# A change to a kernel

A Trainium2 kernel in raw Bass. Each change is traced through the code before it is run; then its result is given, and at the end why.

## The inputs

From the reference program:

~~~python
kernel_name = 'mk_pixart_seq_d4_seqx_r4_d05e4d'
~~~

The reference program's inputs, by name, type and shape:

~~~text
x: float32 [2, 1024, 256]
ctx_1024: float32 [2, 64, 256]
cond_1024: float32 [2, 256]
L0_xcond_Wq: float32 [256, 256]
L0_xcond_bq: float32 [256]
L0_xcond_Wkv: float32 [256, 512]
L0_xcond_bkv: float32 [512]
L0_xcond_Wp: float32 [256, 256]
L0_xcond_bp: float32 [256]
L0_xcond_Wss_q: float32 [256, 512]
L0_xcond_bss_q: float32 [512]
L0_xcond_Wss_kv: float32 [256, 512]
L0_xcond_bss_kv: float32 [512]
L1_xcond_ln_gamma: float32 [256]
L1_xcond_ln_beta: float32 [256]
L1_xcond_Wq: float32 [256, 256]
L1_xcond_Wk: float32 [256, 256]
L1_xcond_Wv: float32 [256, 256]
L1_xcond_router_W: float32 [768, 3]
L1_xcond_router_b: float32 [3]
L1_xcond_e_w1: float32 [3, 768, 512]
L1_xcond_e_b1: float32 [3, 512]
L1_xcond_e_w2: float32 [3, 512, 256]
L1_xcond_e_b2: float32 [3, 256]
L1_xcond_gate_w1: float32 [768, 256]
L1_xcond_gate_b1: float32 [256]
L1_xcond_gate_w2: float32 [256, 256]
L1_xcond_gate_b2: float32 [256]
L1_xcond_out_w: float32 [256, 256]
L1_xcond_out_b: float32 [256]
L2_xcond_W_mod: float32 [256, 1536]
L2_xcond_b_mod: float32 [1536]
L2_xcond_W_qkv: float32 [256, 768]
L2_xcond_b_qkv: float32 [768]
L2_xcond_W_proj: float32 [256, 256]
L2_xcond_b_proj: float32 [256]
L2_xcond_W_qc: float32 [256, 256]
L2_xcond_b_qc: float32 [256]
L2_xcond_W_kvc: float32 [256, 512]
L2_xcond_b_kvc: float32 [512]
L2_xcond_W_cproj: float32 [256, 256]
L2_xcond_b_cproj: float32 [256]
L2_xcond_W_mlp1: float32 [256, 1024]
L2_xcond_b_mlp1: float32 [1024]
L2_xcond_W_mlp2: float32 [1024, 256]
L2_xcond_b_mlp2: float32 [256]
L3_xcond_w_ada: float32 [256, 2304]
L3_xcond_b_ada: float32 [2304]
L3_xcond_w_qkv: float32 [256, 768]
L3_xcond_b_qkv: float32 [768]
L3_xcond_w_so: float32 [256, 256]
L3_xcond_b_so: float32 [256]
L3_xcond_w_q: float32 [256, 256]
L3_xcond_b_q: float32 [256]
L3_xcond_w_kv: float32 [256, 512]
L3_xcond_b_kv: float32 [512]
L3_xcond_w_co: float32 [256, 256]
L3_xcond_b_co: float32 [256]
L3_xcond_w_m1: float32 [256, 2048]
L3_xcond_b_m1: float32 [2048]
L3_xcond_w_m2: float32 [1024, 256]
L3_xcond_b_m2: float32 [256]
~~~

## The kernel

This version passes the check below. Parts that the changes do not touch are left out, as marked.

~~~python
from contextlib import ExitStack
import numpy as np
import concourse.bass as bass
import concourse.mybir as mybir
F32 = mybir.dt.float32
F32R = mybir.dt.float32r
ALU = mybir.AluOpType
ACT = mybir.ActivationFunctionType
X = mybir.AxisListType.X
P = 128
D = 256
KC = D // P
B = 2
L = 1024
T = L // P
NB = 2
TB = T // NB
BLK = TB * P
H = 16
HD = D // H
HC = P // HD
S = 64
SHIFT = 64
E = 3
RH = 512
MC = E * RH // P
HID = 1024
NC_HID = HID // P
TOPK = 16
VS = HD + 1
QK_SCALE = float(HD) ** -0.5
# ... lines 32 to 36 left out
M3_SH_SA, M3_SC_SA, M3_G_SA, M3_SH_CA, M3_SC_CA, M3_G_CA, M3_SH_ML, M3_SC_ML, M3_G_ML = range(20, 38, 2)
N_MOD = 38
M_BG = 38
# ... lines 40 to 42 left out
N_MC = 62
C_BQ0, C_BP0, C_BK0, C_GAMMA, C_BETA, C_GB2, C_OUTB = range(62, 76, 2)
C_BQ2, C_BK2, C_BQC, C_BKC, C_BCP, C_BM1 = 76, 78, 80, 82, 84, 86
C_BQ3, C_BK3, C_BQ3C, C_BK3C, C_BM13 = 94, 96, 98, 100, 102
C_COND, C_B2 = 118, 122
N_COL = 128
N_LN, N_Q, N_RES = 8, 3, 8
N_HT = 2 * N_LN + 2
NP = H // 2
N_RING = 2 + H * T + NP
# ... lines 53 to 59 left out
N_UNIT = T * KC
N_CU = NB * KC
# ... lines 62 to 70 left out
def build(nc, out, g):
    es = ExitStack()
    with es:
        base = (nc.sbuf_base + 63) // 64 * 64
        top = [base]
        def at(name, shape, dt, offset):
            return nc.alloc_sbuf_tensor_at(name, shape, dt, offset=offset)
        def keep(name, shape, dt=F32):
            size = int(np.prod(shape[1:])) * 4
            o = top[0]
            top[0] = o + (size + 31) // 32 * 32
            return at(name, shape, dt, o)
# ... lines 83 to 86 left out
        def sem(name):
            return es.enter_context(nc.semaphore(name))
        ident = keep("ident", [P, P])
        head_mask = keep("head_mask", [P, HC])
        ones_ctx = keep("ones_ctx", [P, 32])
        ones_win = keep("ones_win", [P, 2, 32])
        ones_pair = keep("ones_pair", [P, 2 * HD])
# ... lines 94 to 99 stand in the diff
        vb3 = keep("vb3", [P, D])
        rb = keep("rb", [P, E])
        colT = keep("colT", [P, N_COL])
        mod2 = keep("mod2", [P, B, N_MC])
        kT2 = keep("kT2", [P, 3, KC, B, S])
# ... lines 105 to 109 left out
        mod = keep("mod", [P, N_MC])
# ... lines 111 to 118 left out
        hT = keep("hT", [P, NB, KC, BLK])
# ... lines 120 to 124 left out
        mx = keep("mx", [P, 2, H])
# ... lines 126 to 133 left out
        RA = region(40 * 1024 + 64)
        RC1 = region(34 * 1024)
        RC2 = region(24 * 1024)
        RF = region(48 * 1024)
        assert top[0] <= nc.sbuf_usable_end, (top[0], nc.sbuf_usable_end)
        K1 = 1024
# ... lines 140 to 150 left out
        (wproj, wqc, wcp, wm1, wm2, wqkv3, wso, wq3, wco), e1 = weights(RC1, [
            ("wproj", [P, KC, D]), ("wqc", [P, KC, D]), ("wcp", [P, KC, D]), ("wm1", [P, KC, HID]),
            ("wm2", [P, NC_HID, D]), ("wqkv3", [P, KC, 3 * D]), ("wso", [P, KC, D]), ("wq3", [P, KC, D]),
            ("wco", [P, KC, D])])
        assert e1 <= RC2
        (w3a, w3b), e2 = weights(RC2, [("w3a", [P, KC, 2 * HID]), ("w3b", [P, NC_HID, D])])
# ... lines 157 to 173 left out
        qT = at("qT", [P, NB, KC, BLK], F32, RF + 8 * K1)
        oT = at("oT", [P, NB, KC, BLK], F32, RF + 8 * K1)
# ... lines 176 to 180 left out
        ctxT = at("ctxT", [P, 2, 4, BLK], F32, RF + 24 * K1)
        maxT = at("maxT", [P, NB, BLK], F32, RF + 42 * K1)
        m8 = at("m8", [P, 2, H, TOPK], F32, RF + 22 * K1)
        prob = at("prob", [P, 2, 1024], F32, RF + 24 * K1)
        probT = at("probT", [P, 2, HC, P], F32, RF + 32 * K1)
# ... lines 186 to 192 stand in the diff
        gT = at("gT", [P, NB, KC, BLK], F32, RC2 + 12 * K1)
        g1 = [at("g1_0", [P, KC, BLK], F32, RC2 + 20 * K1), at("g1_1", [P, KC, BLK], F32, RF + 24 * K1)]
        p1 = at("p1", [P, NB, TB, 2, S], F32, RF + 24 * K1)
        pT = at("pT", [E, NB, BLK], F32, RF + 28 * K1)
        p_bc = at("p_bc", [P, NB, E, BLK], F32, RF + 32 * K1)
# ... lines 198 to 220 left out
        w3b_hi = [at("w3b_hi0", [P, NC_HID // 2, D], F32R, RC1), at("w3b_hi1", [P, NC_HID // 2, D], F32R, RC1 + 22 * K1)]
        w3b_lo = at("w3b_lo", [P, NC_HID, D], F32R, RC2 + 16 * K1)
        hs3 = [at("hs3_0", [P, KC, BLK], F32R, RF + 44 * K1), at("hs3_1", [P, KC, BLK], F32R, RF + 32 * K1)]
        prod_lo = [at("prod_lo0", [P, 4, BLK], F32R, RA), at("prod_lo1", [P, 4, BLK], F32R, RF + 16 * K1)]
        prod_hi = [at("prod_hi0", [P, 4, BLK], F32R, RA + 8 * K1), at("prod_hi1", [P, 4, BLK], F32R, RF + 24 * K1)]
# ... lines 226 to 232 stand in the diff
        ra_ld, rc2_ld, out_stored = sem("ra_ld"), sem("rc2_ld"), [sem("out_stored0"), sem("out_stored1")]
        x_ld = [sem("x_ld0"), sem("x_ld1")]
        set_pe, set_act, set_dve, set_pool = sem("set_pe"), sem("set_act"), sem("set_dve"), sem("set_pool")
        mrow_done, mrow_copied = sem("mrow_done"), sem("mrow_copied")
        dve_step, ctx_var, ctx_rstd = sem("dve_step"), sem("ctx_var"), sem("ctx_rstd")
        begun = sem("begun")
        ve_ready, rstd_ready, xhat_ready = sem("ve_ready"), sem("rstd_ready"), sem("xhat_ready")
        ln_turned, hT_ready = sem("ln_turned"), sem("hT_ready")
        q_done, qT_ready = sem("q_done"), sem("qT_ready")
        kblk_ready, kpair_ready, cm_ready, cm_read, cm_turned, maxT_ready, cs_ready, cs_exp, csum_done, cpv_done, co_ready = (sem(n) for n in (
            "kblk_ready", "kpair_ready", "cm_ready", "cm_read", "cm_turned", "maxT_ready", "cs_ready", "cs_exp", "csum_done", "cpv_done", "co_ready"))
        ts_ready, ts_read, top_marked, top_sub, top_exp, top_ready, tp_turned, tpT_ready, tpv_done, to_ready, to_turned, toT_ready = (sem(n) for n in (
            "ts_ready", "ts_read", "top_marked", "top_sub", "top_exp", "top_ready", "tp_turned", "tpT_ready", "tpv_done", "to_ready", "to_turned", "toT_ready"))
        y_done, yT_ready, y_turned, x_final = sem("y_done"), sem("yT_ready"), sem("y_turned"), sem("x_final")
# ... lines 247 to 254 left out
        ot_turned, passed = sem("ot_turned"), sem("passed")
        fill_ld, spread_ld, mrow_ld = sem("fill_ld"), [sem(f"spread_ld{i}") for i in range(4)], [sem("mrow_ld0"), sem("mrow_ld1")]
        h1_done, h1_act, h1_ready, w2_done = (sem(n) for n in (
            "h1_done", "h1_act", "h1_ready", "w2_done"))
        h2_done, h2_ready, w22_done = sem("h2_done"), sem("h2_ready"), sem("w22_done")
        h3_done, h3_read, w32_done = sem("h3_done"), sem("h3_read"), sem("w32_done")
        w3_hi, w3_split, hs3_hi, hs3_lo, h3_hi = sem("w3_hi"), sem("w3_split"), sem("hs3_hi"), [sem("hs3_lo0"), sem("hs3_lo1")], sem("h3_hi")
        prod_pool, prod_dve, lo_pool, lo_dve = sem("prod_pool"), sem("prod_dve"), sem("lo_pool"), sem("lo_dve")
        v_done, v_ready, v2_clear = sem("v_done"), sem("v_ready"), sem("v2_clear")
        ring_ready, ring_read, hi_ready, lo_ready, full_done, full_ready = (sem(n) for n in (
            "ring_ready", "ring_read", "hi_ready", "lo_ready", "full_done", "full_ready"))
        st_ready, st_read, pv2_done, acc_read, mt_ready = (sem(n) for n in (
            "st_ready", "st_read", "pv2_done", "acc_read", "mt_ready"))
# ... lines 268 to 275 stand in the diff
        vectors = ("L0_xcond_bss_q", "L0_xcond_bss_kv", "L2_xcond_b_mod", "L3_xcond_b_ada", "L2_xcond_b_proj",
                   "L2_xcond_b_mlp2", "L3_xcond_b_so", "L3_xcond_b_co", "L3_xcond_b_m2", "L1_xcond_e_b1",
                   "L1_xcond_gate_b1", "L0_xcond_bq", "L0_xcond_bp", "L0_xcond_bkv", "L1_xcond_ln_gamma",
# ... lines 279 to 372 left out
        def _(pe):
            def linear(bank, w, m, src, each=None):
                for c in range(KC):
                    if each is not None:
                        pe.wait_ge(each[0], each[1] + c + 1)
                    ins = pe.matmul(ps[:, bank, :], w[:, c, m * P:(m + 1) * P], src[:, c, :],
                                    start=c == 0, stop=c == KC - 1)
                return ins
# ... lines 381 to 464 left out
            pe.wait_ge(set_dve, 7)
            with pe.Fori(0, B) as b:
                def keep_busy(bank, times):
                    for _ in range(times):
                        pe.matmul(ps[:, bank, :], filler[:, 0:P], filler[:, :], start=True, stop=True)
                def ln(i, k, bank=None):
                    bank = 4 * k if bank is None else bank
                    for t in range(TB):
                        pe.wait_ge(xhat_ready, b * 2 * N_LN * TB + (2 * i + k) * TB + t + 1)
# ... lines 474 to 482 stand in the diff
                        if o_wait is not None:
                            pe.wait_ge(*o_wait)
                        linear(bank, w, 0, src[:, k], each).then_inc(y_done, 1)
                        linear(bank + 1, w, 1, src[:, k]).then_inc(y_done, 1)
                    else:
                        bank = 4 * k if bank is None else bank
                        for c in range(KC):
                            if not whole or c == 0:
                                pe.wait_ge(yT_ready, b * 4 * N_RES + 2 * (2 * i + k) + (KC if whole else c + 1))
                            for t in range(TB):
                                ins = pe.transpose(ps[:, bank + t // 2, t % 2 * D + c * P:t % 2 * D + (c + 1) * P],
                                                   yT[:, k, c, t * P:(t + 1) * P], ident[:, :])
                                if c == KC - 1 and t % 2:
                                    ins.then_inc(y_turned, 1)
                def context_attention(i, norm, col, wq, step, w):
                    t0, h0, u0 = b * T + T // 2 * i, b * 2 * NB + NB * i, b * 2 * N_CU + N_CU * i
                    def token_scores(j):
                        if j % 2:
                            pe.wait_ge(cm_read, t0 + j)
                        for t in range(2 * j, 2 * j + 2):
                            for c in range(KC):
                                for r in range(4):
                                    rows, o = slice(32 * r, 32 * r + 32), t % 2 * D + c * P
# ... lines 506 to 513 left out
                    def key_scores(u):
# ... lines 515 to 519 left out
                        for r in range(4):
                            rows = slice(32 * r, 32 * r + 32)
# ... lines 522 to 524 left out
                        for r in range(4):
                            rows = slice(32 * r, 32 * r + 32)
# ... lines 527 to 864 left out
                for k in range(NB):
                    for m in range(NC_HID + 2):
# ... lines 867 to 876 left out
                        if k == 0 and m == 5:
                            ln(4, 1, bank=6)
                        if k == 1 and m == 4:
# ... lines 880 to 925 stand in the diff
                        for odd in range(2):
# ... lines 927 to 951 stand in the diff
                        pe.wait_ge(qT_ready, b * 2 * N_Q + 4 + t // TB + 1)
                    if t == 0:
                        pe.wait_ge(kblk_ready, b + 1)
                    else:
                        pe.wait_ge(ts_read, t0 + t)
                    for c in range(KC):
                        ins = pe.matmul(ps[:, c, :], qT[:, t // TB, c, t % TB * P:(t % TB + 1) * P],
                                        kblk[:, c, :, :].rearrange("p h s -> p (h s)"), start=True, stop=True)
# ... lines 960 to 968 stand in the diff
                            pe.wait_ge(to_ready, t0 + t)
                        for j in range(4):
                            ins = pe.transpose(ps[:, 2 + half, j * P:(j + 1) * P], prob3[:, t % 3, (4 * half + j) * P:(4 * half + j + 1) * P], ident[:, :])
# ... lines 972 to 1006 left out
                def down(n):
# ... lines 1008 to 1012 left out
                    hi = w3b_hi[m // 4][:, m % 4]
                    for j in range(KC):
                        cols = slice(j * P, (j + 1) * P)
                        for i, (w, part) in enumerate(((hi[:, cols], prod_hi), (w3b_lo[:, m, cols], prod_hi), (hi[:, cols], prod_lo))):
# ... lines 1017 to 1036 stand in the diff
                residual(6, 0, False, wco, (toT_ready, t0 + TB), bank=6)
                top_scores(6)
                residual(6, 0, True, bank=4)
# ... lines 1040 to 1084 left out
        def _(act):
            def affine(dst, src, scale, bias):
                return act.activation(dst, src, ACT.Identity, bias=bias, scale=scale)
# ... lines 1088 to 1097 left out
            for bb in range(B):
                for c in range(KC):
                    col = C_COND + bb * KC + c
# ... lines 1101 to 1122 left out
            with act.Fori(0, B) as b:
                act.wait_ge(begun, b + 1)
                def ln(i, k, cols, bank=None):
                    bank = 4 * k if bank is None else bank
                    act.wait_ge(ln_turned, b * 2 * N_LN + 2 * i + k + 1)
                    def evict(dst, c):
                        if cols is None:
                            return act.activation(dst, ps[:, bank + c, :], ACT.Copy)
                        table, scale, bias = cols
                        return affine(dst, ps[:, bank + c, :], table[:, scale + c:scale + c + 1], table[:, bias + c:bias + c + 1])
                    def high(c):
                        return hs1[:, k, c, :] if i == 1 else hs[:, k, 0, c, :] if i == 4 else hs3[k][:, c, :]
                    if i in (4, 7):
                        for c in range(KC):
                            evict(high(c), c).then_inc(hs2_hi if i == 4 else hs3_hi, 1)
                    for c in range(KC):
                        evict(hT[:, k, c, :], c).then_inc(hT_ready, 1)
                    if i == 1:
# ... lines 1141 to 1150 stand in the diff
                        if done is not None:
                            act.wait_ge(y_done, b * 24 + 2 * done + c + 1)
                        affine(yT[:, k, c, :], ps[:, bank + c, :], 1.0 if scale is None else mod[:, scale + c:scale + c + 1],
                               bias[:, c:c + 1]).then_inc(yT_ready, 1)
                def context_attention(i, norm, norm_cols, col, done, scale, bias, next_ln, cols):
                    h0, u0 = b * 2 * NB + NB * i, b * 2 * N_CU + N_CU * i
                    def maxima(k):
                        act.wait_ge(cm_turned, h0 + k + 1)
                        act.activation(maxT[:, k, :], ps[:, 6 * k, :], ACT.Copy).then_inc(maxT_ready, 1)
                    def exp(u):
                        act.wait_ge(cs_ready, u0 + u + 1)
                        if u >= 2:
                            act.wait_ge(cpv_done, u0 + u - 1)
                        for r in range(0, 4, 2):
                            act.activation(ctxT[:, u % 2, r:r + 2, :], ps[:, r:r + 2, :], ACT.Exp, scale=QK_SCALE).then_inc(cs_exp, 1)
# ... lines 1166 to 1228 left out
                u0 = b * N_RING
                keys, turned = [0], {}
# ... lines 1231 to 1259 left out
                for qk in range(2):
                    col = (C_BQ2, C_BK2)[qk] + 1
# ... lines 1262 to 1295 left out
                for n in range(NB * NC_HID):
# ... lines 1297 to 1307 left out
                    if n == NC_HID + 7:
                        ln(5, 0, (mod, M3_SC_SA, M3_SH_SA), 4)
                mlp_out(w22_done, 1, M_G_M, mod[:, M_BG + 2:M_BG + 2 + KC])
                def window_queries_keys(k):
                    for m in range(KC):
                        act.wait_ge(qk3_done, b * NB * 4 + 4 * k + m + 1)
# ... lines 1314 to 1343 stand in the diff
                    if t >= 3:
                        act.wait_ge(tp_turned, 2 * t0 + 2 * t - 4)
                    act.activation(prob3[:, t % 3, :], ps[:, 0:2, :].rearrange("p a n -> p (a n)"), ACT.Copy).then_inc(ts_read, 1)
                def exp(t):
                    act.wait_ge(top_sub, t0 + t + 1)
                    act.activation(prob3[:, t % 3, :], prob3[:, t % 3, :], ACT.Exp, scale=QK_SCALE).then_inc(top_exp, 1)
                def turned(t):
                    for half in range(2):
                        act.wait_ge(tp_turned, 2 * t0 + 2 * t + half + 1)
                        if t >= 2:
                            act.wait_ge(tpv_done, t0 + t - 1)
                        act.activation(probT[:, t % 2, 4 * half:4 * half + 4, :], ps[:, 2 + half, :].rearrange("p (j q) -> p j q", q=P), ACT.Copy).then_inc(tpT_ready, 1)
# ... lines 1356 to 1360 left out
                def hidden(n):
# ... lines 1362 to 1367 left out
                    col = C_BM13 + NC_HID + m
                    affine(up3[k][:, m % 4, :], ps[:, 5, :], 1.0, colT[:, col:col + 1]).then_inc(h3_read, 1)
                def product_hi(n):
# ... lines 1371 to 1374 left out
                        act.wait_ge(prod_dve, b * N_DVE3 + n + 1 - N_POOL3)
                    act.activation(prod_hi[k][:, m % 4, :], gate3[k][:, m % 4, :], ACT.Copy).then_inc(h3_hi, 1)
# ... lines 1377 to 1391 stand in the diff
                    top_copy(t + 2)
                    turned(t)
                outputs3(3)
                exp(4)
# ... lines 1396 to 1437 left out
        def _(dve):
            steps = [0]
            def link(ins):
                steps[0] += 1
                ins.then_inc(dve_step, 1)
                dve.wait_ge(dve_step, steps[0])
# ... lines 1444 to 1449 left out
            for v in range(2):
                dve.tensor_scalar(s_xh[:, v, :], s_ctx[:, :], s_st[:, 6:7], s_st[:, 10 + v:11 + v], ALU.subtract, ALU.mult)
            dve.tensor_copy(s_xh[:, 2, :], s_ctx[:, :]).then_inc(set_dve, 1)
# ... lines 1453 to 1458 stand in the diff
            link(dve.memset(v_ctx2[:, :, :, :, :], 0.0))
            dve.wait_ge(set_dve, 2)
            dve.wait_ge(set_pe, 3)
            def plus_biases(first, bank, lot, lots, chunks):
                n = lots * chunks
                rows = ps[:, bank, :].rearrange("p (q i s) -> p s i q", q=4, i=4)
# ... lines 1465 to 1514 left out
            with dve.Fori(0, B) as b:
                dve.sem_clear(dve_step)
                steps[0] = 0
                def statistics(i, k):
                    for t in range(TB):
                        ins = dve.bn_stats(st[:, k, t, :], x[:, TB * k + t, :])
                    link(ins)
                    for t in range(TB):
                        ins = dve.bn_aggr(mv[:, k, t, :], st[:, k, t, :])
                    link(ins)
                    dve.tensor_scalar(ve[:, k, :], mv[:, k, :, 1], EPS5 if i < 2 else EPS6, None, ALU.add).then_inc(ve_ready, 1)
                def normalise(i, k):
                    dve.wait_ge(rstd_ready, b * 2 * N_LN + 2 * i + k + 1)
                    for t in range(TB):
                        dve.tensor_scalar(xhat[:, TB * k + t, :], x[:, TB * k + t, :], mv[:, k, t, 0:1], rstd[:, k, t:t + 1], ALU.subtract, ALU.mult).then_inc(xhat_ready, 1)
                def residual(i, k, bank=None):
                    bank = 4 * k if bank is None else bank
                    for j in range(TB // 2):
                        dve.wait_ge(y_turned, b * 4 * N_RES + 2 * (2 * i + k) + j + 1)
                        two = x[:, TB * k + 2 * j:TB * k + 2 * j + 2, :].rearrange("p t d -> p (t d)")
                        ins = dve.tensor_tensor(two, two, ps[:, bank + j, :], ALU.add)
                    return ins
# ... lines 1537 to 1543 left out
                def build_keys(i):
                    for c in range(KC):
                        dve.tensor_tensor(kblk[:, c, :, :], kT[:, i, c, :].unsqueeze(1).broadcast_to([P, HC, S]),
                                                head_mask[:, :].unsqueeze(2).broadcast_to([P, HC, S]), ALU.mult)
                    dve.tensor_copy(vx[:, :, 0:2 * HD], v_ctx[:, i, :, :])
                    dve.tensor_copy(vx[:, :, 2 * HD:], ones_ctx[:, :].unsqueeze(1).broadcast_to([P, HC, 64 - 2 * HD])).then_inc(kblk_ready, 1)
# ... lines 1550 to 1563 left out
                def context_attention(i, step):
                    t0, u0 = b * T + T // 2 * i, b * 2 * N_CU + N_CU * i
# ... lines 1566 to 1726 left out
                u0 = b * N_RING
# ... lines 1728 to 1733 left out
                def low_parts(qk):
                    dve.wait_ge(hi_ready, b * 2 * KC + qk + 1)
                    col = (C_BQ2, C_BK2)[qk]
# ... lines 1737 to 1794 left out
                def add_v3(k):
                    dve.wait_ge(v3_done, b * NB + k + 1)
                    for j in range(2):
                        t = TB * k + 2 * j
                        for odd in range(2):
# ... lines 1800 to 1839 stand in the diff
                def taken_by_head(t):
                    return taken[:, t % 2, :].rearrange("p (h s) -> p h s", s=S)
                def best(t):
                    dve.wait_ge(ts_read, t0 + t + 1)
                    dve.sem_inc(passed, 1)
# ... lines 1845 to 1870 left out
                def times(n):
                    k, m = n // NC_HID, n % NC_HID
                    dve.wait_ge(h3_read, n0 + n + 1)
                    dve.tensor_tensor(gate3[k][:, m % 4, :], gate3[k][:, m % 4, :], up3[k][:, m % 4, :], ALU.mult).then_inc(prod_dve, 1)
                def product_lo(n):
                    k, m = n // NC_HID, n % NC_HID
                    dve.wait_ge(h3_hi, n0 + n + 1)
                    dve.tensor_tensor(prod_lo[k][:, m % 4, :], gate3[k][:, m % 4, :], prod_hi[k][:, m % 4, :].bitcast(F32), ALU.subtract).then_inc(lo_dve, 1)
                def add(k, bank):
                    link(residual(6, k, bank))
                    statistics(7, k)
                for t in range(T):
                    best(t)
# ... lines 1884 to 1894 stand in the diff
                    mask(t)
                divide(7)
# ... lines 1897 to 1915 left out
        def _(pool):
# ... lines 1917 to 1922 left out
            with pool.Fori(0, B) as b:
                def ln(i, blocks=range(NB)):
                    for k in blocks:
                        pool.wait_ge(ve_ready, b * 2 * N_LN + 2 * i + k + 1)
                        pool.tensor_tensor(rstd[:, k, :], ve[:, k, :], minus_half[:, :], ALU.pow).then_inc(rstd_ready, 1)
# ... lines 1928 to 1935 left out
                for i, (parts, w, dims) in enumerate(((w1p, w1, "p e c n -> p (e c n)"), (w2p, w2, "p m n -> p (m n)"))):
                    hi, lo, whole = (t[(slice(None),) * len(t.shape)].rearrange(dims) for t in (parts[0], parts[1], w))
# ... lines 1938 to 1995 left out
                def split3(i, hi, lo, whole):
                    pool.tensor_copy(hi, whole).then_inc(w3_hi, 1)
                    pool.wait_ge(w3_hi, b * 3 + i + 1)
                    pool.tensor_tensor(lo, whole, hi.bitcast(F32), ALU.subtract).then_inc(w3_split, 1)
                pool.wait_ge(rc2_ld, b * 32 + 32)
                pool.wait_ge(w_split, b * 2 + 2)
                pool.sem_inc(passed, 1)
                split3(0, w3ap[0][:, :, :], w3ap[1][:, :, :], w3a[:, :, :])
                pool.wait_ge(q_done, b * 4 * N_Q + 8)
                pool.sem_inc(passed, 1)
                split3(1, w3b_hi[0][:, :, :], w3b_lo[:, 0:NC_HID // 2, :], w3b[:, 0:NC_HID // 2, :])
                ln(4)
                ln(5, (0,))
                pool.wait_ge(h2_done, b * NB * NC_HID + NB * NC_HID)
                pool.sem_inc(passed, 1)
                pairs = v3[:, :, :, :].rearrange("p t (j o) d -> p (t j) o d", o=2)
# ... lines 2012 to 2027 stand in the diff
                    sc = prob3[:, t % 3, :].rearrange("p (h s) -> p h s", s=S)
                    pool.tensor_tensor(sc, sc, m8[:, t % 2, :, 0].unsqueeze(2).broadcast_to([P, H, S]), ALU.subtract).then_inc(top_sub, 1)
                def tokens3_lo(k):
                    pool.wait_ge(hT_ready, b * 2 * N_HT + 2 * (16 + k + 1))
                    pool.tensor_tensor(hTlo[:, k, :, :], hT[:, k, :, :], hs3[k][:, :, :].bitcast(F32), ALU.subtract).then_inc(hs3_lo[k], 1)
                n0 = b * NB * NC_HID
                def times(n):
                    pool.wait_ge(h3_read, n0 + n + 1)
                    pool.tensor_tensor(gate3[0][:, n % 4, :], gate3[0][:, n % 4, :], up3[0][:, n % 4, :], ALU.mult).then_inc(prod_pool, 1)
                def product_lo(n):
# ... lines 2038 to 2046 stand in the diff
                centre(5)
                tokens3_lo(0)
# ... lines 2049 to 2061 left out
def constants():
    row = np.arange(P)
    head_mask = (row[:, None] // HD == np.arange(HC)).astype(np.float32)
# ... lines 2065 to 2073 left out
    parity = (row[:, None] // HD % 2 == np.arange(2)).astype(np.float32)
    minus_max = np.zeros((P, KC, 2, S), np.float32)
    for c in range(KC):
        for odd in range(2):
            minus_max[2 * c + odd::32, c, odd] = -1
    minus_max = minus_max.reshape(P, KC, P)
# ... lines 2080 to 2095 left out
~~~

## The check

Each version is built for the chip and then run in the instruction-level simulator with its race detector on. The run must end, and the outputs must be finite and agree with the reference within bounds. A version can fail by a data race, a semaphore race, a deadlock, NaN or inf, wrong values, a read of memory that it has not written, or a refusal by the build. The simulator fills memory that was never written with NaN and refuses most reads of bytes that still belong to an earlier tile.

## Change 1, to the kernel above

~~~diff
--- before.py
+++ after.py
@@ -94,6 +94,7 @@
         parity = keep("parity", [P, 2])
         minus_max = keep("minus_max", [P, KC, P])
         mxw = keep("mxw", [P, T, P])
+        bk3 = keep("bk3", [P, 2, KC])
         minus_half = keep("minus_half", [P, TB])
         sel3 = keep("sel3", [E, E, P])
         vb2 = keep("vb2", [P, D])
@@ -186,7 +187,7 @@
         vx = at("vx", [P, HC, 64], F32, RF + 40 * K1)
         o_tok = at("o_tok", [P, 2, D], F32, RF + 42 * K1)
         wprobT = at("wprobT", [P, 2, HC, P], F32, RF + 32 * K1)
-        wkblk = at("wkblk", [P, 2, HC, P], F32, RF + 40 * K1)
+        maxW = at("maxW", [P, NB, BLK], F32, RF + 42 * K1)
         vw = at("vw", [P, N_VW], F32R, RC2)
         p1T = at("p1T", [P, NB, BLK], F32R, RC2 + 8 * K1)
         p1lo = at("p1lo", [S, NB, BLK], F32R, RF + 8 * K1)
@@ -226,7 +227,7 @@
         taken = at("taken", [P, 2, H * S], F32, RA + 16 * K1)
         prob3 = at("prob3", [P, 3, H * S], F32, RA + 24 * K1)
         v3 = at("v3", [P, T, H, 32], F32, RA)
-        kT3 = at("kT3", [P, NB, KC, BLK], F32, RA + 16 * K1)
+        kp3 = at("kp3", [P, NB, 2, KC, BLK], F32, RA + 16 * K1)
         ps = es.enter_context(nc.psum_tensor("ps", [P, 8, 512], F32))
         consts_ld, ident_ld, rows_ld, ctx_ld = sem("consts_ld"), sem("ident_ld"), sem("rows_ld"), sem("ctx_ld")
         s_mod_ld, s_kv_ld, s_l1_ld, rc1_ld = sem("s_mod_ld"), sem("s_kv_ld"), sem("s_l1_ld"), sem("rc1_ld")
@@ -268,8 +269,8 @@
         w_hi, w_split, hs_lo, h2_lo = sem("w_hi"), sem("w_split"), sem("hs_lo"), sem("h2_lo")
         qk3_done, qk3_ready, v3_done, v3_ready, v3_clear = (sem(n) for n in (
             "qk3_done", "qk3_ready", "v3_done", "v3_ready", "v3_clear"))
-        wk_ready, ws_ready, ws_read, wp_exp, wp_turned, wpT_ready, wpv_done, wo_ready = (sem(n) for n in (
-            "wk_ready", "ws_ready", "ws_read", "wp_exp", "wp_turned", "wpT_ready", "wpv_done", "wo_ready"))
+        wt_ready, wt_read, wm_turned, maxW_ready, ws_ready, wp_exp, wpv_done, wo_ready = (sem(n) for n in (
+            "wt_ready", "wt_read", "wm_turned", "maxW_ready", "ws_ready", "wp_exp", "wpv_done", "wo_ready"))
         block = es.enter_context(nc.Block())
         def rows(a):
             return a.rearrange("(k p) n -> p k n", p=P)
@@ -474,9 +475,10 @@
                         for c in range(KC):
                             ins = pe.transpose(ps[:, bank + c, t * P:(t + 1) * P], xhat[:, TB * k + t, c * P:(c + 1) * P], ident[:, :])
                     ins.then_inc(ln_turned, 1)
-                def query(i, k, ln_i, w):
-                    linear(4 * k + 2, w, 0, hT[:, k], (hT_ready, b * 2 * N_HT + 2 * (ln_i + k))).then_inc(q_done, 1)
-                    linear(4 * k + 3, w, 1, hT[:, k]).then_inc(q_done, 1)
+                def query(i, k, ln_i, w, bank=None):
+                    bank = 4 * k + 2 if bank is None else bank
+                    linear(bank, w, 0, hT[:, k], (hT_ready, b * 2 * N_HT + 2 * (ln_i + k))).then_inc(q_done, 1)
+                    linear(bank + 1, w, 1, hT[:, k]).then_inc(q_done, 1)
                 def residual(i, k, turn, w=None, o_wait=None, src=oT, bank=None, each=None, whole=False):
                     if not turn:
                         bank = 4 * k + 2 if bank is None else bank
@@ -880,46 +882,60 @@
                             residual(4, 0, True, bank=4, whole=True)
                         if k == 1 and m == 7:
                             ln(5, 0, bank=4)
-                def window_queries_keys(k):
-                    for m in range(2 * KC):
-                        linear(4 * k + m, wqkv3, m, hT[:, k], (hT_ready, b * 2 * N_HT + 2 * (12 + k)) if m == 0 else None).then_inc(qk3_done, 1)
-                        if k == 0 and m == 1:
-                            residual(4, 1, True)
+                u0 = b * N_UNIT
+                def window_linear(k, m):
+                    linear(4 * k + m, wqkv3, m, hT[:, k], (hT_ready, b * 2 * N_HT + 2 * (12 + k)) if m == 0 else None).then_inc(qk3_done, 1)
                 def window_v(k):
-                    pe.wait_ge(qk3_ready, b * NB + k + 1)
+                    if k == 1:
+                        pe.wait_ge(qk3_ready, b * NB + 2)
                     for t in range(TB):
                         for c in range(KC):
-                            ins = pe.matmul(ps[:, 4 * k + t // 2, t % 2 * D:(t % 2 + 1) * D], hT[:, k, c, t * P:(t + 1) * P],
+                            ins = pe.matmul(ps[:, 6 - 2 * k + t // 2, t % 2 * D:(t % 2 + 1) * D], hT[:, k, c, t * P:(t + 1) * P],
                                             wqkv3[:, c, 2 * D:3 * D], start=c == 0, stop=c == KC - 1)
                     ins.then_inc(v3_done, 1)
-                window_queries_keys(0)
-                window_v(0)
-                ln(5, 1)
-                u0 = b * N_UNIT
+                def window_tokens(u):
+                    t, c = u // KC, u % KC
+                    k, o = t // TB, t % TB * P
+                    bank = 2 * (u % 2) if u < TB * KC else 0
+                    if u == 0:
+                        pe.wait_ge(qk3_ready, b * NB + 1)
+                    elif u == TB * KC:
+                        pe.wait_ge(qk3_ready, b * NB + 2)
+                    if u > TB * KC:
+                        pe.wait_ge(wt_read, u0 + u)
+                    elif u >= 2:
+                        pe.wait_ge(wt_read, u0 + u - 1)
+                    for r in (0, 2, 1, 3):
+                        rows = slice(32 * r, 32 * r + 32)
+                        ins = pe.matmul(ps[:, bank + r // 2, r % 2 * D:(r % 2 + 1) * D], qT[rows, k, c, o:o + P], kp3[rows, k, :, c, o:o + P], start=True, stop=True)
+                    ins.then_inc(wt_ready, 1)
+                def window_turn_maxima(k):
+                    pe.wait_ge(wt_read, u0 + TB * KC * (k + 1))
+                    for t in range(TB):
+                        ins = pe.transpose(ps[:, 2 - 2 * k, t * P:(t + 1) * P], mxw[:, TB * k + t, :], ident[:, :])
+                    ins.then_inc(wm_turned, 1)
                 def window_scores(u):
                     t, c = u // KC, u % KC
-                    pe.wait_ge(wk_ready, u0 + u + 1)
+                    k, o = t // TB, t % TB * P
                     if u == 0:
-                        pe.wait_ge(v3_ready, b * NB + 1)
-                    if u >= 2:
-                        pe.wait_ge(ws_read, u0 + u - 1)
-                    for half in range(2):
-                        ins = pe.matmul(ps[:, 2 * (u % 2) + half, :], qT[:, t // TB, c, t % TB * P:(t % TB + 1) * P],
-                                        wkblk[:, u % 2, 4 * half:4 * half + 4, :].rearrange("p h s -> p (h s)"), start=True, stop=True)
+                        pe.wait_ge(v3_ready, b * NB + NB)
+                    else:
+                        pe.wait_ge(wp_exp, u0 + u)
+                    if u % (TB * KC) == 0:
+                        pe.wait_ge(maxW_ready, b * NB + k + 1)
+                    for odd in range(2):
+                        for r in range(4):
+                            rows = slice(32 * r, 32 * r + 32)
+                            pe.matmul(ps[:, 4 + r, odd * P:(odd + 1) * P], kp3[rows, k, odd, c, o:o + P], qT[rows, k, c, o:o + P], start=True, stop=False)
+                        for r in range(4):
+                            rows = slice(32 * r, 32 * r + 32)
+                            ins = pe.matmul(ps[:, 4 + r, odd * P:(odd + 1) * P], minus_max[rows, c, odd * S:odd * S + 1].broadcast_to([32, P]), maxW[rows, k, o:o + P], start=False, stop=True)
                     ins.then_inc(ws_ready, 1)
-                def window_turn(u):
+                def window_values(u):
+                    t, c = u // KC, u % KC
                     pe.wait_ge(wp_exp, u0 + u + 1)
                     if u == 0:
-                        pe.wait_ge(v3_ready, b * NB + NB)
                         pe.wait_ge(v3_clear, b + 1)
-                    else:
-                        pe.wait_ge(wpT_ready, u0 + u)
-                    for j in range(HC):
-                        ins = pe.transpose(ps[:, 4 + j // 4, j % 4 * P:(j % 4 + 1) * P], prob[:, u % 2, j * P:(j + 1) * P], ident[:, :])
-                    ins.then_inc(wp_turned, 1)
-                def window_values(u):
-                    t, c = u // KC, u % KC
-                    pe.wait_ge(wpT_ready, u0 + u + 1)
                     if u >= 2:
                         pe.wait_ge(wo_ready, u0 + u - 1)
                     for part in range(2):
@@ -927,25 +943,43 @@
                             for j in range(4):
                                 h = 2 * j + odd
                                 lhsT = v3[:, t, HC * c + h, :] if part == 0 else ones_win[:, odd, :]
-                                ins = pe.matmul(ps[32 * j:32 * j + 32, 6 + u % 2, part * P:(part + 1) * P], lhsT, wprobT[:, u % 2, h, :],
+                                ins = pe.matmul(ps[32 * j:32 * j + 32, 2 + u % 2, part * P:(part + 1) * P], lhsT, wprobT[:, u % 2, h, :],
                                                 start=odd == 0, stop=odd == 1)
                     ins.then_inc(wpv_done, 1)
-                window_scores(0)
-                window_scores(1)
-                window_queries_keys(1)
+                window_linear(0, 0)
+                window_linear(0, 1)
+                residual(4, 1, True)
+                window_linear(0, 2)
+                window_linear(0, 3)
+                window_v(0)
+                ln(5, 1)
+                window_tokens(0)
+                window_tokens(1)
+                pe.wait_ge(v3_ready, b * NB + 1)
+                for m in range(2 * KC):
+                    window_linear(1, m)
+                    window_tokens(2 + m)
+                window_tokens(6)
+                window_tokens(7)
                 window_v(1)
-                window_turn(0)
+                window_tokens(8)
+                window_turn_maxima(0)
                 for u in range(N_UNIT):
-                    if u + 2 < N_UNIT:
-                        window_scores(u + 2)
-                    window_values(u)
-                    if u + 1 < N_UNIT:
-                        window_turn(u + 1)
-                    if u == N_UNIT - 3:
-                        pe.wait_ge(ws_read, u0 + N_UNIT - 1)
+                    window_scores(u)
+                    if u:
+                        window_values(u - 1)
+                    if u + 9 < N_UNIT:
+                        window_tokens(u + 9)
+                    if u == 7:
+                        window_turn_maxima(1)
+                    elif u == 9:
                         residual(5, 0, False, wso, (wo_ready, u0 + N_UNIT // 2), bank=0)
-                residual(5, 0, True, bank=2)
-                residual(5, 1, False, wso, (wo_ready, u0 + N_UNIT))
+                    elif u == 11:
+                        residual(5, 0, True, bank=0, whole=True)
+                    elif u == 14:
+                        ln(6, 0, bank=0)
+                query(2, 0, 14, wq3, bank=0)
+                window_values(N_UNIT - 1)
                 t0 = b * T
                 def top_scores(t):
                     if t % TB == 0:
@@ -960,9 +994,7 @@
                     ins.then_inc(ts_ready, 1)
                 def top_turn(t):
                     pe.wait_ge(top_ready, t0 + t + 1)
-                    if t == 0:
-                        pe.wait_ge(qT_ready, b * 2 * N_Q + 6)
-                    else:
+                    if t:
                         pe.wait_ge(toT_ready, t0 + t)
                     for half in range(2):
                         if half and t:
@@ -1017,20 +1049,22 @@
                             ins = pe.matmul(ps[:, 6 * (1 - k) + j, :], w, part[k][:, m % 4, :],
                                             start=m == 0 and i == 0, stop=m == NC_HID - 1 and i == 2)
                     ins.then_inc(w32_done, 1)
-                ln(6, 0)
+                top_scores(0)
+                residual(5, 1, False, wso, (wo_ready, u0 + N_UNIT))
                 residual(5, 1, True)
-                query(2, 0, 14, wq3)
-                top_scores(0)
+                top_scores(1)
+                keep_busy(3, 8)
                 ln(6, 1)
                 query(2, 1, 14, wq3)
-                top_scores(1)
                 for t in range(TB):
-                    top_scores(t + 2)
-                    keep_busy(5, 4)
                     if t:
+                        top_scores(t + 2)
+                        keep_busy(5, 4)
                         top_turn_outputs(t - 1)
-                    keep_busy(5, 10)
+                        keep_busy(5, 10)
                     top_turn(t)
+                    if t == 0:
+                        top_scores(2)
                     top_values(t)
                 keep_busy(5, 4)
                 top_turn_outputs(3)
@@ -1141,10 +1175,11 @@
                         for c in range(KC):
                             ins = evict(high(c), c)
                         ins.then_inc(hs1_hi, 1)
-                def query(i, k, col):
+                def query(i, k, col, bank=None):
+                    bank = 4 * k + 2 if bank is None else bank
                     for c in range(KC):
                         act.wait_ge(q_done, b * 4 * N_Q + 2 * (2 * i + k) + c + 1)
-                        ins = affine(qT[:, k, c, :], ps[:, 4 * k + 2 + c, :], 1.0, colT[:, col + c:col + c + 1])
+                        ins = affine(qT[:, k, c, :], ps[:, bank + c, :], 1.0, colT[:, col + c:col + c + 1])
                     ins.then_inc(qT_ready, 1)
                 def residual(k, bank, scale, bias, done=None):
                     for c in range(KC):
@@ -1314,30 +1349,31 @@
                         affine(qT[:, k, m, :], ps[:, 4 * k + m, :], 1.0, colT[:, C_BQ3 + m:C_BQ3 + m + 1])
                     for m in range(KC):
                         act.wait_ge(qk3_done, b * NB * 4 + 4 * k + KC + m + 1)
-                        ins = affine(kT3[:, k, m, :], ps[:, 4 * k + KC + m, :], 1.0, colT[:, C_BK3 + m:C_BK3 + m + 1])
+                        for odd in range(2):
+                            ins = affine(kp3[:, k, odd, m, :], ps[:, 4 * k + KC + m, :], parity[:, odd:odd + 1], bk3[:, odd, m:m + 1])
                     ins.then_inc(qk3_ready, 1)
                 window_queries_keys(0)
                 ln(5, 1, (mod, M3_SC_SA, M3_SH_SA))
                 u0 = b * N_UNIT
+                def window_maxima(k):
+                    act.wait_ge(wm_turned, b * NB + k + 1)
+                    act.activation(maxW[:, k, :], ps[:, 2 - 2 * k, :], ACT.Copy).then_inc(maxW_ready, 1)
                 def window_exp(u):
-                    act.wait_ge(ws_read, u0 + u + 1)
-                    act.activation(prob[:, u % 2, :], prob[:, u % 2, :], ACT.Exp, scale=QK_SCALE).then_inc(wp_exp, 1)
-                def window_copy(u):
-                    act.wait_ge(wp_turned, u0 + u + 1)
+                    act.wait_ge(ws_ready, u0 + u + 1)
                     if u >= 2:
                         act.wait_ge(wpv_done, u0 + u - 1)
-                    act.activation(wprobT[:, u % 2, :, :], ps[:, 4:6, :].rearrange("p a (j q) -> p (a j) q", q=P), ACT.Copy).then_inc(wpT_ready, 1)
-                window_exp(0)
-                window_exp(1)
+                    act.activation(wprobT[:, u % 2, :, :].rearrange("p (r o) q -> p r (o q)", o=2), ps[:, 4:8, 0:2 * P], ACT.Exp, scale=QK_SCALE).then_inc(wp_exp, 1)
                 window_queries_keys(1)
-                window_copy(0)
+                window_maxima(0)
                 for u in range(N_UNIT):
-                    if u + 1 < N_UNIT:
-                        window_copy(u + 1)
-                    if u + 2 < N_UNIT:
-                        window_exp(u + 2)
-                for k in range(NB):
-                    residual(k, 6 * k, M3_G_SA, mod[:, M_BG + 4:M_BG + 4 + KC], 8 + k)
+                    window_exp(u)
+                    if u == 7:
+                        window_maxima(1)
+                    elif u == 9:
+                        residual(0, 0, M3_G_SA, mod[:, M_BG + 4:M_BG + 4 + KC], 8)
+                    elif u == 14:
+                        ln(6, 0, (mod, M3_SC_CA, M3_SH_CA), 0)
+                query(2, 0, C_BQ3C, 0)
                 t0 = b * T
                 def top_copy(t):
                     act.wait_ge(ts_ready, t0 + t + 1)
@@ -1377,15 +1413,14 @@
                 def mlp3_out(k):
                     act.wait_ge(w32_done, n0 + k * NC_HID + NC_HID)
                     residual(k, 6 * (1 - k), M3_G_ML, mod[:, M_BG + 8:M_BG + 8 + KC])
-                ln(6, 0, (mod, M3_SC_CA, M3_SH_CA))
-                query(2, 0, C_BQ3C)
                 top_copy(0)
+                residual(1, 6, M3_G_SA, mod[:, M_BG + 4:M_BG + 4 + KC], 9)
+                top_copy(1)
+                exp(0)
                 ln(6, 1, (mod, M3_SC_CA, M3_SH_CA))
                 query(2, 1, C_BQ3C)
-                top_copy(1)
+                turned(0)
                 top_copy(2)
-                exp(0)
-                turned(0)
                 for t in range(1, TB):
                     outputs3(t - 1)
                     exp(t)
@@ -1453,6 +1488,9 @@
             dve.wait_ge(set_pe, 1)
             dve.tensor_copy(colT[:, :], ps[:, 0, 0:N_COL]).then_inc(set_dve, 1)
             dve.wait_ge(consts_ld, 13 * 16)
+            dve.wait_ge(set_dve, 2)
+            for odd in range(2):
+                dve.tensor_scalar(bk3[:, odd, :], colT[:, C_BK3:C_BK3 + KC], parity[:, odd:odd + 1], None, ALU.mult)
             dve.wait_ge(ident_ld, 16)
             dve.tensor_copy(filler[:, :].rearrange("p (a q) -> p a q", q=P), ident[:, :].unsqueeze(1).broadcast_to([P, TB, P]))
             dve.memset(mxw[:, :, :], 0.0)
@@ -1800,40 +1838,41 @@
                             o = HD * odd
                             ins = dve.tensor_tensor(
                                 v3[:, t:t + 2, :, :].rearrange("p t (j o) d -> p t j o d", o=2)[:, :, :, odd, o:o + HD],
-                                ps[:, 4 * k + j, :].rearrange("p (t j d) -> p t j d", t=2, d=2 * HD)[:, :, :, o:o + HD],
+                                ps[:, 6 - 2 * k + j, :].rearrange("p (t j d) -> p t j d", t=2, d=2 * HD)[:, :, :, o:o + HD],
                                 vb3[:, :].rearrange("p (j d) -> p j d", d=2 * HD)[:, :, o:o + HD].unsqueeze(1).broadcast_to([P, 2, H // 2, HD]), ALU.add)
                     ins.then_inc(v3_ready, 1)
                 w0 = b * N_UNIT
-                def window_centre(u):
-                    dve.wait_ge(ws_ready, w0 + u + 1)
-                    sc = ps[:, 2 * (u % 2):2 * (u % 2) + 2, :].rearrange("p a (h s) -> p (a h) s", s=P)
-                    link(dve.tensor_reduce(mx[:, u % 2, 0:HC], sc, X, ALU.max))
-                    if u >= 2:
-                        dve.wait_ge(wp_turned, w0 + u - 1)
-                    dve.tensor_tensor(prob[:, u % 2, :].rearrange("p (h s) -> p h s", s=P), sc,
-                                      mx[:, u % 2, 0:HC].unsqueeze(2).broadcast_to([P, HC, P]), ALU.subtract).then_inc(ws_read, 1)
+                def window_maximum(u):
+                    t, c = u // KC, u % KC
+                    bank = 2 * (u % 2) if u < TB * KC else 0
+                    dve.wait_ge(wt_ready, w0 + u + 1)
+                    dve.tensor_reduce(mxw[:, t, :].rearrange("p (r n) -> p r n", r=4)[:, :, 2 * c:2 * c + 2],
+                                      ps[:, bank:bank + 2, :].rearrange("p a (g o s) -> p (a g) o s", g=2, o=2), X, ALU.max).then_inc(wt_read, 1)
                 def window_divide(u):
                     t, c = u // KC, u % KC
                     dve.wait_ge(wpv_done, w0 + u + 1)
                     r = rs[:, u % 2 * P:(u % 2 + 1) * P]
-                    link(dve.reciprocal(r, ps[:, 6 + u % 2, P:2 * P]))
-                    dve.tensor_tensor(oT[:, t // TB, c, t % TB * P:(t % TB + 1) * P], ps[:, 6 + u % 2, 0:P], r, ALU.mult).then_inc(wo_ready, 1)
+                    link(dve.reciprocal(r, ps[:, 2 + u % 2, P:2 * P]))
+                    dve.tensor_tensor(oT[:, t // TB, c, t % TB * P:(t % TB + 1) * P], ps[:, 2 + u % 2, 0:P], r, ALU.mult).then_inc(wo_ready, 1)
                 normalise(5, 1)
                 add_v3(0)
-                window_centre(0)
-                window_centre(1)
+                for u in range(TB * KC):
+                    window_maximum(u)
                 add_v3(1)
+                window_maximum(TB * KC)
                 for u in range(N_UNIT):
-                    if u + 2 < N_UNIT:
-                        window_centre(u + 2)
-                    window_divide(u)
-                link(residual(5, 0, 2))
-                statistics(6, 0)
-                normalise(6, 0)
-                link(residual(5, 1))
-                statistics(6, 1)
-                build_keys(2)
-                normalise(6, 1)
+                    if u:
+                        window_divide(u - 1)
+                    if u + 9 < N_UNIT:
+                        window_maximum(u + 9)
+                    if u == 10:
+                        build_keys(2)
+                    elif u == 11:
+                        link(residual(5, 0, 0))
+                        statistics(6, 0)
+                    elif u == 13:
+                        normalise(6, 0)
+                window_divide(N_UNIT - 1)
                 t0 = b * T
                 def scores_by_head(t):
                     return prob3[:, t % 3, :].rearrange("p (h s) -> p h s", s=S)
@@ -1884,11 +1923,16 @@
                     if t == TB + 1:
                         add(0, 4)
                     mark(t)
+                    if t == 0:
+                        link(residual(5, 1))
+                        statistics(6, 1)
                     if t in (TB, TB + 1):
                         divide(t - 1)
                     if t == TB + 1:
                         normalise(7, 0)
                     next_best(t)
+                    if t == 0:
+                        normalise(6, 1)
                     if t and t not in (TB, TB + 1):
                         divide(t - 1)
                     mark_next(t)
@@ -2012,16 +2056,10 @@
                 pool.memset(pairs[:, :, 0, HD:2 * HD], 0.0)
                 pool.memset(pairs[:, :, 1, 0:HD], 0.0).then_inc(v3_clear, 1)
                 ln(5, (1,))
-                u0 = b * N_UNIT
-                for u in range(N_UNIT):
-                    t, c = u // KC, u % KC
-                    if u % N_UNIT in (0, N_UNIT // 2):
-                        pool.wait_ge(qk3_ready, b * NB + t // TB + 1)
-                    if u >= 2:
-                        pool.wait_ge(ws_ready, u0 + u - 1)
-                    pool.tensor_tensor(wkblk[:, u % 2, :, :], kT3[:, t // TB, c, t % TB * P:(t % TB + 1) * P].unsqueeze(1).broadcast_to([P, HC, P]),
-                                       head_mask[:, :].unsqueeze(2).broadcast_to([P, HC, P]), ALU.mult).then_inc(wk_ready, 1)
-                ln(6)
+                pool.wait_ge(v3_ready, b * NB + NB)
+                pool.sem_inc(passed, 1)
+                split3(2, w3b_hi[1][:, :, :], w3b_lo[:, NC_HID // 2:, :], w3b[:, NC_HID // 2:, :])
+                ln(6, (0,))
                 t0 = b * T
                 def centre(t):
                     pool.wait_ge(top_marked, t0 + t + 1)
@@ -2038,9 +2076,7 @@
                     pool.wait_ge(h3_hi, n0 + n + 1)
                     pool.tensor_tensor(prod_lo[0][:, n % 4, :], gate3[0][:, n % 4, :], prod_hi[0][:, n % 4, :].bitcast(F32), ALU.subtract).then_inc(lo_pool, 1)
                 centre(0)
-                pool.wait_ge(v3_ready, b * NB + NB)
-                pool.sem_inc(passed, 1)
-                split3(2, w3b_hi[1][:, :, :], w3b_lo[:, NC_HID // 2:, :], w3b[:, NC_HID // 2:, :])
+                ln(6, (1,))
                 for t in range(1, 5):
                     centre(t)
                 ln(7, (0,))
~~~

### Trace

1. Hunks in order.
 - `bk3` is a new [P,2,KC] constant.
 - `wkblk` gives way to `maxW` at RF+42K.
 - `kT3` (8 KiB) becomes `kp3` (16 KiB) at RA+16K.
 - Semaphores `wk_ready`, `ws_read`, `wp_turned`, `wpT_ready` are replaced by `wt_ready`, `wt_read`, `wm_turned`, `maxW_ready`.
 - PE `query` takes a bank.
 - The PE window phase becomes token scores, turned maxima, key-major scores and values.
 - `top_turn` loses its `qT_ready` wait. The start of the top phase is reordered on PE, ACT and DVE.
 - ACT writes `kp3`, exponentiates PSUM straight into `wprobT`, and moves block 0 of residual 5 and ln(6,0) into the window loop.
 - DVE builds `bk3`, reduces maxima, and hosts `build_keys(2)`, residual(5,0) and normalise(6,0).
 - Pool drops the key masks and moves `split3(2)` and `ln(6)`.

2. `bk3`: is it built from ready data? DVE waits `consts_ld` 13*16 and `set_dve` 2. The `s_xh` copy is increment 1 and the `colT` copy is increment 2. The [P,1] scalar `parity[:, odd:odd+1]` is legal. ACT uses [P,1] scale and bias, giving parity*ps + parity*bias, so the opposite head's rows are zero. ACT reads it only after many DVE→PE→ACT chains. Growth is 32 bytes; the total cannot be formed.

3. `kp3` bytes: 2*2*2*512*4 = 16384, covering RA+16K..32K. `v3` ends at RA+16K. `taken` (16..24K) and `prob3` slots 0 and 1 (24..32K) overlap it. The first `prob3` write is `top_copy(0)`, behind `ts_ready`, which PE signals after `window_scores(15)`. PE matmuls complete in order, so all `kp3` reads are over. `mark(0)` follows `ts_read`. What held RA+24..32K during MLP2 is left out. PE has finished that MLP's matmuls before `qk3_done`.

4. `maxW`: 4 KiB at RF+42..46K. `vx` is 40..42K and `wprobT` 32..40K, so both are disjoint, which matters because `build_keys(2)` now writes `vx` at u=10. `o_tok` and `hs3_0` overlap it but are written in the later top phase. The address of `kblk` is left out.

5. First banks. `window_linear(0,m)` uses 0..3. `window_v(0)` now uses 6 and 7 with no wait. Is ACT still reading MLP output there? `residual(4,1,True)` precedes it on PE and waits `yT_ready` for both chunks, which follow the ACT evictions. tokens(0) waits `qk3_ready` +1 and takes 0,1; tokens(1) takes 2,3. Before `window_linear(1,2)` needs bank 6, PE waits `v3_ready` +1. Banks 4,5 were ln(5,1), released by the `hT_ready` waits.

6. Token ring. tokens(2) waits `wt_read` 1, so maximum(0) freed 0,1. tokens(7) waits 6. `window_v(1)` writes 4,5 after `qk3_ready` 2. tokens(8) uses bank 0 and waits 7, so maximum(6) has left 0,1. The turn of maxima k=0 waits 8 and writes bank 2, last read by maximum(7). DVE does 0..7, add_v3(1), then 8, while PE issues 6, 7, v(1), 8: no cycle. tokens(9) waits 9, and tokens(15), issued at u=6, waits 15.

7. Layout of maxima: input `(a g) o s` is [P,4,2,128] with r=2a+g, matching `bank + r // 2` and `r % 2 * D`. Output columns are 32r+2c+odd. After the transpose these are rows, which `minus_max` selects at `2*c+odd::32`. Signs and head order match. The untouched `mxw` columns are zero from the memset.

8. Row tiles: in `for r in (0, 2, 1, 3)` tiles r=0 and r=1 both write all four quadrants of `bank`, in disjoint columns. The Trainium skill's PSUM page warns that different row tiles may not write one bank at the same time, and says the hardware reports a collision. Tile 2 alone stands between them, and no semaphore does. The matmuls are one PE stream, each is its own group with `start=True`, and each column range is written once, so the clearing of written-bits by r=1 harms no partial sum of r=0. In program order the values are right. Whether this check models overlap between row tiles cannot be read from the code. This stays open as the main risk.

9. Scores. u=0 waits `v3_ready` 2 and `maxW_ready` 1 and fills 4..7, columns 0..255. Each start/stop pair in a bank closes before the other `odd` opens, because odd is the outer loop. The step-0 stationary operand is a free-dimension broadcast. u=1 waits `wp_exp` 1. ACT reads `ps[:, 4:8, 0:2*P]` as [P,4,256] into heads (2r, 2r+1), the layout that `window_values` reads as h=2j+odd. For u>=2 the `wpv_done` wait frees the `wprobT` slot.

10. Values. values(0) writes bank 2 after `wp_exp` 1. ACT ran `window_maxima(0)` before exp(0), so bank 2 is free. values(2) waits `wo_ready` 1. The divide writes `oT`, which shares bytes with `qT`: divide(u) follows values(u), which follows scores(u), and tokens(u) came earlier still, so the query bytes are dead.

11. Middle trip. At u=7 the turn k=1 waits 16; DVE does maximum(15) at its u=6. It writes bank 0, and ACT copies it after exp(7). scores(8) waits `maxW_ready` 2. At u=9 residual(5,0) waits `wo_ready` 8, satisfied by divide(7) at DVE u=8, and writes 0,1. At u=11 the `whole` wait covers both evictions before transposing into 0,1. DVE adds at its u=11 after divide(10), whose values precede it on PE.

12. Late trip. normalise(6,0) at u=13 needs Pool `ln(6,(0,))`, behind `split3(2)`, which needs only `v3_ready` 2. That split writes RC1+22K..26K over `wqkv3`, whose last reader is `window_v(1)`, so the wait covers it. PE ln(6,0) at u=14 gets xhat from DVE u=13, and ACT evicts after exp(14). query(2,0) goes to 0,1 behind the `hT_ready` waits; values(15) waits `wp_exp` 16. No loop of waits appears. The address of `xhat` is left out.

13. Top start. PE does scores(0), residual(5,1), scores(1). ACT does copy(0), residual(1,6), copy(1), exp(0). `y_done` index 9 agrees. `keep_busy(3,8)` writes bank 3 after `wo_ready` 16, so divide(15) has read it. DVE does best(0), mark(0), residual(5,1), next_best(0), normalise(6,1). Pool does centre(0) before `ln(6,(1,))`, and centre waits `top_marked`. Could that close a cycle? Only if `top_marked` came later than mark(0). The increment is in left-out lines; its name and centre's place suit `mark`.

14. Removed `qT_ready` +6 in `top_turn(0)`: ACT evicts query(2,1) before `turned(0)`, so any PE work behind `tpT_ready` finds banks 6,7 read. top_turn writes 2,3. scores(2) then waits `ts_read` 2, already met by copy(1). ACT takes `top_copy(2)` after `turned(0)`, and PE issues scores(2) before values(0). Later trips request scores 3, 4, 5, each once.

15. Weighing: bank reuse, alias order and counts all close. What remains is overlap of row tiles in one bank in `window_tokens` (B, if modelled), the unseen `top_marked` (D) and unseen addresses. The riskiest new access is `kp3` over `prob3`, closed by `ts_ready` after the last window matmuls. The forecast is a pass, with a bank conflict as the runner-up.

Verdict before the run: it passes the check (chance of passing: 74 in 100).

### Result

The version failed with a data race.

~~~text
PsumBankConflict: PSUM bank conflict (core 0): PE WRITE(ps) and the earlier PE WRITE(ps) both use PSUM bank 0, partitions 0-31, and nothing orders them: the earlier instruction is PE instruction #2399 and engine PE is only synchronized with PE instructions through #2382. PSUM collision: two Tensor Engine matmuls from different row tiles (stationary operands at SBUF partitions 0 and 32, tiling mode 32x128) write the same PSUM bank quadrant (partitions 0-127 and 0-127) without ordering. The PE array runs different row tiles of one tiling mode concurrently; on trn2 this is NRT error 1004 (PSUM_COLLISION) at 4 or more fp32 columns per matmul and silently wrong sums at 1-2 columns.
Prior Instruction I-4816 :  PE Matmult wait:S[qk3_ready]>=R[PE_tmp_588] out=[dt.float32@ps_set:[[4096, 128], [1, 256]]] in=[dt.float32@kp3_214_set:[[4096, 32], [1024, 2], [1, 128]], dt.float32@qT_143_set:[[2048, 32], [1, 128]]] start_tensor_calc=True stop_tensor_calc=True tile_size=(32, 128) tile_position=(0, 0) 
Current Instruction I-4818 :  PE Matmult out=[dt.float32@ps_set+256:[[4096, 128], [1, 256]]] in=[dt.float32@kp3_214_set+131072:[[4096, 32], [1024, 2], [1, 128]], dt.float32@qT_143_set+65536:[[2048, 32], [1, 128]]] start_tensor_calc=True stop_tensor_calc=True tile_size=(32, 128) tile_position=(32, 0) 
~~~

## Trying a fix

Step 8 already found this fault. The message's two writes are `window_tokens` at row tiles 0 and 32, `ps` columns 0 and 256 of bank 0. Tiles 2 and 3 share bank 1 likewise. A semaphore wait can separate each pair; no four banks stay free.

~~~diff
--- before.py
+++ after.py
@@ -270,6 +270,6 @@
         qk3_done, qk3_ready, v3_done, v3_ready, v3_clear = (sem(n) for n in (
             "qk3_done", "qk3_ready", "v3_done", "v3_ready", "v3_clear"))
-        wt_ready, wt_read, wm_turned, maxW_ready, ws_ready, wp_exp, wpv_done, wo_ready = (sem(n) for n in (
-            "wt_ready", "wt_read", "wm_turned", "maxW_ready", "ws_ready", "wp_exp", "wpv_done", "wo_ready"))
+        wt_half, wt_ready, wt_read, wm_turned, maxW_ready, ws_ready, wp_exp, wpv_done, wo_ready = (sem(n) for n in (
+            "wt_half", "wt_ready", "wt_read", "wm_turned", "maxW_ready", "ws_ready", "wp_exp", "wpv_done", "wo_ready"))
         block = es.enter_context(nc.Block())
         def rows(a):
@@ -908,5 +908,9 @@
                     for r in (0, 2, 1, 3):
                         rows = slice(32 * r, 32 * r + 32)
+                        if r == 1:
+                            pe.wait_ge(wt_half, u0 + u + 1)
                         ins = pe.matmul(ps[:, bank + r // 2, r % 2 * D:(r % 2 + 1) * D], qT[rows, k, c, o:o + P], kp3[rows, k, :, c, o:o + P], start=True, stop=True)
+                        if r == 2:
+                            ins.then_inc(wt_half, 1)
                     ins.then_inc(wt_ready, 1)
                 def window_turn_maxima(k):
~~~

Tile 2's matmul completes after tile 0's, so its increment, awaited before tile 1, orders both pairs. The next unit on a bank already waits for DVE's read. `wt_half` rises once per unit, matching `u0 + u + 1`, and each later increment follows the earlier wait, so no cycle or semaphore race arises. New risks are the semaphore total and faults hidden behind this one: the bytes under `kp3`, the address of `kblk`, and the place of `top_marked`. Chance of passing: 80 in 100.

The patched version passed the check.

The pass confirms that awaiting `wt_half` between the pairs orders the row tiles of each bank; the patched version was not run on a chip. The patch cures the fault and keeps the change's design. It gives up the overlap of tiles 0 and 2 with tiles 1 and 3 in a unit. No other printed place needs the same wait: `window_scores` gives each row tile its own bank. The other hunks were not tested alone.

## Why change 1 failed

Different row tiles of one tiling mode may not write one PSUM bank quadrant at the same time, and software must order them. The rule is in the message and in the PSUM page of the Trainium skill. Disjoint columns do not lift it.

Before the change, `window_scores` multiplied full 128-partition slices of `qT` by masked keys in `wkblk`, so no two row tiles met in the window scores.

A chip is at risk too: the skill reports error 1004 at four or more fp32 columns, and each matmul here writes 256. The failing version on hardware: not run.

The trace in hindsight. Step 8 found the pair, the shared bank, the missing semaphore and the skill's warning, then weighed written-bits and values ("In program order the values are right"), though the collision depends on neither. It left the matter open as something the code could not settle. The page it cited demands synchronization by software, and the code has no wait between r=0 and r=1; that should have made a failure the forecast. Step 15 then ranked this below a pass. It also called `kp3` over `prob3` the riskiest new access, though the access that step 8 had left open was the pair in `window_tokens`.

The `top_marked` doubt in step 13 is in lines the repair leaves alone, and the patched version passed.

To carry over. When matmuls run on different row tiles of one tiling mode and write the same quadrant of one PSUM bank, look for a semaphore wait that orders them. Disjoint columns, issue order and one intervening matmul of a third row tile do not order them.
